# A change to a kernel

A Trainium2 kernel in Tile for eight cores. Each change is traced through the code before it is run; then its result is given, and at the end why.

## The inputs

From the reference program:

~~~python
kernel_name = 'mk_seq_postln_d1_jaxref_r4_e8e2b7'
~~~

The reference program's inputs, by name, type and shape, before any split over the cores:

~~~text
L0_attn_x: bfloat16 [8, 512, 256]
L0_attn_Wk: bfloat16 [256, 256]
L0_attn_Wq: bfloat16 [256, 256]
L0_attn_Wv: bfloat16 [256, 256]
L0_attn_Wo: bfloat16 [256, 256]
L0_attn_bo: bfloat16 [256]
L0_attn_kln_g: bfloat16 [16]
L0_attn_kln_b: bfloat16 [16]
L0_attn_qln_g: bfloat16 [16]
L0_attn_qln_b: bfloat16 [16]
L0_ffn_router_w: bfloat16 [8, 256]
L0_ffn_router_b: bfloat16 [8]
L0_ffn_temperature: bfloat16 [1]
L0_ffn_wg: bfloat16 [8, 256, 512]
L0_ffn_wp: bfloat16 [8, 256, 512]
L0_ffn_wo: bfloat16 [8, 512, 256]
~~~

## The kernel

This version passes the check below.

~~~python
import concourse.bass as bass
import concourse.tile as tile
from concourse import mybir
F32 = mybir.dt.float32
BF = mybir.dt.bfloat16
I32 = mybir.dt.int32
ALU = mybir.AluOpType
ACTF = mybir.ActivationFunctionType
AX = mybir.AxisListType
EPS = 1e-5
def input_shard_spec():
    return {"L0_attn_x": (("core_a", "core_b", "hbm"), None, None)}
def kernel(tc, ins, outs):
    nc = tc.nc
    out = outs[0]
    x_d = ins["L0_attn_x"]
    with (
        tc.sbuf_pool(name="const", bufs=1) as cp,
        tc.sbuf_pool(name="wts", bufs=1) as wp_,
        tc.sbuf_pool(name="act", bufs=1) as ap_,
        tc.sbuf_pool(name="work", bufs=3) as wk,
        tc.psum_pool(name="ps_s", bufs=2) as ps_s,
        tc.psum_pool(name="ps_a", bufs=1) as ps_a,
        tc.psum_pool(name="ps_m", bufs=1) as ps_m,
        tc.psum_pool(name="ps_o", bufs=2) as ps_o,
    ):
        nc.scalar.preload_act_table_set("natural_log_exp_and_others")
        x_tok = ap_.tile([128, 4, 256], BF, name="x_tok")
        Wsb = {n: wp_.tile([128, 2, 256], BF, name=f"sb_{n}") for n in ("Wk", "Wq", "Wv", "Wo")}
        def load_w(eng, n):
            eng.dma_start(out=Wsb[n][:], in_=ins["L0_attn_" + n].rearrange("(b p) e -> p b e", p=128))
        p4 = cp.tile([16, 4], BF, name="p4")
        def load_p(eng, i):
            n = ("qln_g", "qln_b", "kln_g", "kln_b")[i]
            eng.dma_start(out=p4[:, i:i + 1], in_=ins["L0_attn_" + n].rearrange("(d o) -> d o", o=1))
        for hf in range(2):
            nc.sync.dma_start(out=x_tok[:, 2 * hf:2 * hf + 2], in_=x_d[0, 256 * hf:256 * hf + 256].rearrange("(b p) e -> p b e", p=128))
        load_w(nc.scalar, "Wk")
        load_w(nc.scalar, "Wq")
        load_p(nc.sync, 0)
        load_p(nc.sync, 1)
        load_p(nc.scalar, 2)
        load_p(nc.scalar, 3)
        load_w(nc.sync, "Wv")
        load_w(nc.sync, "Wo")
        rwb = cp.tile([8, 256], BF, name="rwb")
        nc.sync.dma_start(out=rwb[:], in_=ins["L0_ffn_router_w"][:, :])
        bo_b = cp.tile([128, 256], BF, name="bo_b")
        nc.sync.dma_start(out=bo_b[:], in_=ins["L0_attn_bo"][:].partition_broadcast(128))
        rb_b = cp.tile([128, 8], BF, name="rb_b")
        nc.sync.dma_start(out=rb_b[:], in_=ins["L0_ffn_router_b"][:].partition_broadcast(128))
        tmp_b = cp.tile([128, 1], BF, name="tmp_b")
        nc.sync.dma_start(out=tmp_b[:], in_=ins["L0_ffn_temperature"][:].partition_broadcast(128))
        wg = [wp_.tile([128, 2, 2, 512], BF, name=f"wg{h}") for h in range(4)]
        wpj = [wp_.tile([128, 2, 2, 512], BF, name=f"wpj{h}") for h in range(4)]
        wo = [wp_.tile([128, 2, 4, 256], BF, name=f"wo{h}") for h in range(4)]
        for h in range(4):
            e = slice(2 * h, 2 * h + 2)
            nc.sync.dma_start(out=wg[h][:], in_=ins["L0_ffn_wg"][e].rearrange("e (k p) f -> p e k f", p=128))
        for h in range(4):
            e = slice(2 * h, 2 * h + 2)
            nc.sync.dma_start(out=wpj[h][:], in_=ins["L0_ffn_wp"][e].rearrange("e (k p) f -> p e k f", p=128))
            nc.sync.dma_start(out=wo[h][:], in_=ins["L0_ffn_wo"][e].rearrange("e (k p) f -> p e k f", p=128))
        ident = cp.tile([128, 128], BF, name="ident")
        nc.gpsimd.memset(ident[:], 0.0)
        nc.gpsimd.affine_select(out=ident[:], in_=ident[:], compare_op=ALU.not_equal, fill=1.0, base=0, pattern=[[-1, 128]], channel_multiplier=1)
        blk = cp.tile([128, 8, 16], BF, name="blk")
        nc.vector.memset(blk[:], 1.0 / 16)
        nc.gpsimd.affine_select(out=blk[:], in_=blk[:], compare_op=ALU.is_ge, fill=0.0, base=0, pattern=[[-16, 8], [0, 16]], channel_multiplier=1)
        nc.gpsimd.affine_select(out=blk[:], in_=blk[:], compare_op=ALU.is_ge, fill=0.0, base=15, pattern=[[16, 8], [0, 16]], channel_multiplier=-1)
        blk2 = blk[:].rearrange("p a b -> p (a b)")
        cen = cp.tile([128, 128], BF, name="cen")
        nc.vector.tensor_tensor(out=cen[:], in0=ident[:], in1=blk2, op=ALU.subtract)
        r16 = cp.tile([16, 8, 16], BF, name="r16")
        nc.vector.tensor_copy(r16[:], ident[0:16, 0:16].unsqueeze(1).to_broadcast([16, 8, 16]))
        epsc = cp.tile([128, 1], F32, name="epsc")
        nc.vector.memset(epsc[:], EPS)
        mhalf = cp.tile([128, 1], F32, name="mhalf")
        nc.vector.memset(mhalf[:], -0.5)
        onesf = cp.tile([128, 128], F32, name="onesf")
        nc.vector.memset(onesf[:], 1.0)
        va = ap_.tile([128, 4, 16, 17], BF, name="va")
        nc.gpsimd.memset(va[:], 1.0)
        e0 = cp.tile([128, 128], BF, name="e0")
        nc.gpsimd.memset(e0[:], 0.0)
        nc.gpsimd.memset(e0[0:1, :], 1.0)
        aTs = ap_.tile([128, 2, 512], BF, name="aTs")
        nc.gpsimd.memset(aTs[:], 0.0)
        identf = cp.tile([128, 128], F32, name="identf")
        nc.gpsimd.tensor_copy(identf[:], ident[:])
        xT = ap_.tile([128, 2, 512], BF, name="xT")
        WT = {n: wp_.tile([128, 2, 256], BF, name=f"T_{n}") for n in Wsb}
        def xT_part(k):
            pt = ps_a.tile([128, 512], BF, name="pt", tag="a")
            for b in range(4):
                nc.tensor.transpose(pt[:, b * 128:(b + 1) * 128], x_tok[:, b, k * 128:(k + 1) * 128], ident[:])
            (nc.scalar.copy if k else nc.vector.tensor_copy)(xT[:, k, :], pt[:])
        def wT_cen(n, cp_eng):
            pw = ps_m.tile([128, 512], F32, name="pw", tag="m")
            for k in range(2):
                for fb in range(2):
                    nc.tensor.matmul(pw[:, k * 256 + fb * 128:k * 256 + fb * 128 + 128], lhsT=Wsb[n][:, fb, k * 128:(k + 1) * 128], rhs=cen[:], start=True, stop=True, skip_group_check=True)
            cp_eng(WT[n][:].rearrange("p k f -> p (k f)"), pw[:])
        def wT_plain(n, cp_eng):
            pw = ps_m.tile([128, 512], BF, name="pwb", tag="m")
            for k in range(2):
                for fb in range(2):
                    nc.tensor.transpose(pw[:, k * 256 + fb * 128:k * 256 + fb * 128 + 128], Wsb[n][:, fb, k * 128:(k + 1) * 128], ident[:])
            cp_eng(WT[n][:].rearrange("p k f -> p (k f)"), pw[:])
        kT = [ap_.tile([128, 512], BF, name=f"kT{c}") for c in range(2)]
        qm = [ap_.tile([128, 4, 8, 128], BF, name=f"qm{c}") for c in range(2)]
        def qk_norm(t, n, c):
            pq = ps_s.tile([128, 2, 512], F32, name="pq", tag="s")
            for k in range(2):
                nc.tensor.matmul(pq[:, 0, :], lhsT=WT[n][:, k, c * 128:(c + 1) * 128], rhs=xT[:, k, :], start=(k == 0), stop=(k == 1))
            sq = wk.tile([128, 512], BF, name="sq")
            nc.scalar.activation(sq[:], pq[:, 0, :], ACTF.Square)
            nc.tensor.matmul(pq[:, 1, :], lhsT=blk2, rhs=sq[:], start=True, stop=True)
            rs = wk.tile([128, 512], F32, name="rs")
            nc.scalar.activation(rs[:], pq[:, 1, :], ACTF.Ln, bias=epsc[:])
            nc.scalar.activation(rs[:], rs[:], ACTF.Exp, scale=-0.5)
            qn = wk.tile([128, 512], BF, name="qn")
            nc.vector.tensor_tensor(out=qn[:], in0=pq[:, 0, :], in1=rs[:], op=ALU.mult)
            return qn
        def k_fin(c, kn):
            nc.vector.tensor_scalar(out=kT[c][:], in0=kn[:], scalar1=gb[:, 2:3], scalar2=gb[:, 3:4], op0=ALU.mult, op1=ALU.add)
        def q_fin(c, qn):
            qv = qn[:].rearrange("p (b i) -> p b i", b=4)
            for a in range(8):
                eng = nc.gpsimd if a in (3, 6, 7) else nc.vector
                eng.tensor_scalar(out=qm[c][:, :, a, :], in0=qv, scalar1=sc[:, a:a + 1], scalar2=bs[:, a:a + 1], op0=ALU.mult, op1=ALU.add)
        def v_part(b):
            pv = ps_a.tile([128, 256], F32, name="pv", tag="a")
            for k in range(2):
                nc.tensor.matmul(pv[:], lhsT=xT[:, k, b * 128:(b + 1) * 128], rhs=WT["Wv"][:, k, :], start=(k == 0), stop=(k == 1))
            (nc.vector.tensor_copy if b % 2 else nc.scalar.copy)(va[:, b, :, 0:16], pv[:].rearrange("p (h d) -> p h d", d=16))
        xT_part(0)
        xT_part(1)
        wT_cen("Wk", nc.vector.tensor_copy)
        wT_cen("Wq", nc.scalar.copy)
        gb = cp.tile([128, 4], F32, name="gb")
        pgb4 = ps_a.tile([128, 4], F32, name="pgb4", tag="a")
        nc.tensor.matmul(pgb4[:], lhsT=r16[:].rearrange("p a d -> p (a d)"), rhs=p4[:], start=True, stop=True)
        nc.vector.tensor_copy(gb[:], pgb4[:])
        sc = cp.tile([128, 8], F32, name="sc")
        bs = cp.tile([128, 8], F32, name="bs")
        nc.vector.tensor_scalar(out=sc[:], in0=blk[:, :, 0], scalar1=gb[:, 0:1], scalar2=None, op0=ALU.mult)
        nc.vector.tensor_scalar(out=bs[:], in0=blk[:, :, 0], scalar1=gb[:, 1:2], scalar2=None, op0=ALU.mult)
        kn = qk_norm(1, "Wk", 0)
        qn = qk_norm(0, "Wq", 0)
        k_fin(0, kn)
        q_fin(0, qn)
        wT_plain("Wv", nc.vector.tensor_copy)
        kn = qk_norm(1, "Wk", 1)
        qn = qk_norm(0, "Wq", 1)
        for b in range(4):
            v_part(b)
        k_fin(1, kn)
        q_fin(1, qn)
        wT_plain("Wo", nc.vector.tensor_copy)
        rwf = cp.tile([8, 256], F32, name="rwf")
        nc.gpsimd.tensor_copy(rwf[:], rwb[:])
        rwT = cp.tile([128, 2, 8], F32, name="rwT")
        itemp = cp.tile([128, 1], F32, name="itemp")
        nitemp = cp.tile([128, 1], F32, name="nitemp")
        rbt = cp.tile([128, 8], F32, name="rbt")
        srw = cp.tile([128, 8], F32, name="srw")
        def router_setup():
            prw = ps_a.tile([128, 2, 8], F32, name="prw", tag="a")
            for k in range(2):
                nc.tensor.transpose(prw[:, k, :], rwf[:, k * 128:(k + 1) * 128], identf[0:8, 0:8])
            nc.vector.tensor_copy(rwT[:], prw[:])
            psr = ps_a.tile([128, 8], F32, name="psr", tag="a")
            for k in range(2):
                nc.tensor.matmul(psr[:], lhsT=onesf[:], rhs=rwT[:, k, :], start=(k == 0), stop=(k == 1))
            nc.vector.tensor_copy(srw[:], psr[:])
            nc.vector.tensor_scalar(out=itemp[:], in0=tmp_b[:], scalar1=0.1, scalar2=None, op0=ALU.max)
            nc.vector.reciprocal(itemp[:], itemp[:])
            nc.vector.tensor_scalar(out=nitemp[:], in0=itemp[:], scalar1=-1.0, scalar2=None, op0=ALU.mult)
            nc.vector.tensor_scalar(out=rbt[:], in0=rb_b[:], scalar1=itemp[:], scalar2=None, op0=ALU.mult)
        x1 = ap_.tile([128, 4, 256], F32, name="x1")
        x1b = ap_.tile([128, 4, 256], BF, name="x1b")
        x1T = ap_.tile([128, 2, 512], BF, name="x1T")
        la = ap_.tile([128, 4, 8], F32, name="la")
        cm = ap_.tile([8, 4], F32, name="cm")
        IBS = (0, 1, 2, 3)
        banks = [(ib, cg, j) for ib in IBS for cg in range(4) for j in range(ib + 1)]
        units = [banks[i:i + 2] for i in range(0, len(banks), 2)]
        last_unit = {}
        for u, un in enumerate(units):
            for ib, cg, j in un:
                last_unit[ib, cg] = u
        Pt = {}
        def do_S(u):
            st = ps_s.tile([128, 2, 512], F32, name="st", tag="s")
            P = wk.tile([128, 2, 512], BF, name="P", tag="P", bufs=6)
            for i, (ib, cg, j) in enumerate(units[u]):
                c, hg = cg // 2, cg % 2
                nc.tensor.matmul(st[:, i, :], lhsT=kT[c][:, j * 128:(j + 1) * 128], rhs=qm[c][:, ib, 4 * hg:4 * hg + 4, :], start=True, stop=True)
            nc.scalar.activation(P[:], st[:], ACTF.Exp)
            for i, (ib, cg, j) in enumerate(units[u]):
                if j == ib:
                    pv = P[:, i, :].rearrange("p (h i) -> p h i", i=128)
                    nc.gpsimd.affine_select(out=pv, in_=pv, compare_op=ALU.is_ge, fill=0.0, base=0, pattern=[[0, 4], [1, 128]], channel_multiplier=-1)
                Pt[ib, cg, j] = P[:, i, :]
        po = {}
        def do_AV(ib, cg):
            if cg == 0:
                po[ib] = ps_o.tile([128, 16, 17], F32, name="po", tag="o")
            for a in range(4):
                h = 4 * cg + a
                for j in range(ib + 1):
                    nc.tensor.matmul(po[ib][:, h, :], lhsT=Pt[ib, cg, j][:, a * 128:(a + 1) * 128], rhs=va[:, j, h, :], start=(j == 0), stop=(j == ib), skip_group_check=True)
        ch = {}
        def ch0(ib):
            cs = slice(ib * 128, ib * 128 + 128)
            rc = wk.tile([128, 16], F32, name="rc")
            nc.vector.reciprocal(rc[:], po[ib][:, :, 16])
            at = wk.tile([128, 16, 16], BF, name="at")
            nc.vector.tensor_tensor(out=at[:], in0=po[ib][:, :, 0:16], in1=rc[:].unsqueeze(2).to_broadcast([128, 16, 16]), op=ALU.mult)
            py = ps_a.tile([128, 512], F32, name="py", tag="a")
            ch[ib, "py"] = py
            nc.tensor.matmul(py[:, 0:256], lhsT=ident[:], rhs=x_tok[:, ib, :], start=True, stop=False, skip_group_check=True)
            nc.tensor.matmul(py[:, 0:256], lhsT=ident[:], rhs=bo_b[:], start=False, stop=False, skip_group_check=True)
            for k in range(2):
                nc.tensor.matmul(py[:, 256 + k * 128:384 + k * 128], lhsT=ident[:], rhs=xT[:, k, cs], start=False, stop=False, skip_group_check=True)
                nc.tensor.matmul(py[:, 256 + k * 128:384 + k * 128], lhsT=bo_b[:, k * 128:(k + 1) * 128], rhs=e0[:], start=False, stop=False, skip_group_check=True)
            ch[ib, "at"] = at
        def ch1(ib):
            cs = slice(ib * 128, ib * 128 + 128)
            atv = ch[ib, "at"][:].rearrange("p h d -> p (h d)")
            pt = ps_o.tile([128, 2, 128], BF, name="ptt", tag="o")
            for k in range(2):
                nc.tensor.transpose(pt[:, k, :], atv[:, k * 128:(k + 1) * 128], ident[:])
            aT = wk.tile([128, 2, 128], BF, name="aT")
            nc.vector.tensor_tensor(out=aT[:], in0=pt[:], in1=aTs[:, :, cs], op=ALU.add)
            ch[ib, "aT"] = aT
        def ch2(ib):
            cs = slice(ib * 128, ib * 128 + 128)
            py, aT = ch[ib, "py"], ch[ib, "aT"]
            for k in range(2):
                for f in range(2):
                    nc.tensor.matmul(py[:, 256 + k * 128:384 + k * 128], lhsT=WT["Wo"][:, f, k * 128:(k + 1) * 128], rhs=aT[:, f, :], start=False, stop=(f == 1), skip_group_check=True)
            for f in range(2):
                nc.tensor.matmul(py[:, 0:256], lhsT=aT[:, f, :], rhs=WT["Wo"][:, f, :], start=False, stop=(f == 1), skip_group_check=True)
            yT = wk.tile([128, 2, 128], F32, name="yT")
            nc.scalar.copy(yT[:].rearrange("p k t -> p (k t)"), py[:, 256:512])
            ch[ib, "yT"] = yT
            st = wk.tile([128, 6], F32, name="bnst")
            nc.vector.bn_stats(out=st[:], in_=py[:, 0:256])
            mv = wk.tile([128, 2], F32, name="bnmv")
            nc.vector.bn_aggr(out=mv[:], in_=st[:])
            rs = wk.tile([128, 1], F32, name="bnrs")
            nc.vector.tensor_tensor(out=rs[:], in0=mv[:, 1:2], in1=epsc[:], op=ALU.add)
            nc.gpsimd.tensor_tensor(out=rs[:], in0=rs[:], in1=mhalf[:], op=ALU.pow)
            ch[ib, "mv"], ch[ib, "rs"] = mv, rs
        def ch3(ib):
            mv, rs, yT = ch[ib, "mv"], ch[ib, "rs"], ch[ib, "yT"]
            pr = ps_o.tile([128, 8], F32, name="pr", tag="o")
            for k in range(2):
                nc.tensor.matmul(pr[:], lhsT=yT[:, k, :], rhs=rwT[:, k, :], start=(k == 0), stop=(k == 1))
            nrs = wk.tile([128, 1], F32, name="nrs")
            nc.vector.tensor_tensor(out=nrs[:], in0=rs[:], in1=nitemp[:], op=ALU.mult)
            s0 = wk.tile([128, 8], F32, name="s0")
            nc.vector.scalar_tensor_tensor(out=s0[:], in0=srw[:], scalar=mv[:, 0:1], in1=pr[:], op0=ALU.mult, op1=ALU.subtract)
            s1 = wk.tile([128, 8], F32, name="s1")
            nc.vector.scalar_tensor_tensor(out=s1[:], in0=s0[:], scalar=nrs[:], in1=rbt[:], op0=ALU.mult, op1=ALU.add)
            mx = wk.tile([128, 1], F32, name="mx")
            nc.vector.tensor_reduce(out=mx[:], in_=s1[:], axis=AX.X, op=ALU.max, negate=True)
            ex = wk.tile([128, 8], F32, name="ex")
            es = wk.tile([128, 1], F32, name="es")
            nc.scalar.activation(ex[:], s1[:], ACTF.Exp, bias=mx[:], accum_out=es[:])
            nc.scalar.activation(es[:], es[:], ACTF.Ln)
            nc.vector.tensor_scalar(out=la[:, ib, :], in0=s1[:], scalar1=mx[:], scalar2=es[:], op0=ALU.add, op1=ALU.subtract)
            nc.vector.tensor_scalar(out=x1[:, ib, :], in0=ch[ib, "py"][:, 0:256], scalar1=mv[:, 0:1], scalar2=rs[:], op0=ALU.subtract, op1=ALU.mult)
            nc.gpsimd.tensor_copy(x1b[:, ib, :], x1[:, ib, :])
        def ch4(ib):
            cs = slice(ib * 128, ib * 128 + 128)
            pl = ps_o.tile([8, 128], F32, name="pl", tag="o")
            nc.tensor.transpose(pl[:], la[:, ib, :], identf[:])
            nc.vector.tensor_reduce(out=cm[:, ib:ib + 1], in_=pl[:], axis=AX.X, op=ALU.max)
            pt = ps_a.tile([128, 2, 128], BF, name="px1", tag="a")
            for k in range(2):
                nc.tensor.transpose(pt[:, k, :], x1b[:, ib, k * 128:(k + 1) * 128], ident[:])
            nc.vector.tensor_copy(x1T[:, :, cs], pt[:])
        rg = [ap_.tile([128, 8, 4, 128], BF, name=f"rg{b}") for b in range(4)]
        gq = []
        def g_mm(dst, b, e):
            for f in range(4):
                for k in range(2):
                    nc.tensor.matmul(dst[:, f * 128:(f + 1) * 128], lhsT=wg[e // 2][:, e % 2, k, f * 128:(f + 1) * 128], rhs=x1T[:, k, b * 128:b * 128 + 128], start=(k == 0), stop=(k == 1), skip_group_check=True)
        def g_one(b, e):
            pg = ps_m.tile([128, 512], F32, name="pg", tag="m")
            g_mm(pg, b, e)
            nc.vector.tensor_scalar(out=rg[b][:, e].rearrange("p f t -> p (f t)"), in0=pg[:], scalar1=0.0, scalar2=None, op0=ALU.max)
        def g_two(b, e):
            pg = ps_s.tile([128, 2, 512], F32, name="pg2", tag="s")
            g_mm(pg[:, 0], b, e)
            g_mm(pg[:, 1], b, e + 1)
            nc.scalar.activation(rg[b][:, e:e + 2].rearrange("p e f t -> p e (f t)"), pg[:], ACTF.Relu)
        def fill(n):
            while n > 0 and gq:
                b, e = gq[0]
                if n >= 2 and e % 2 == 0 and free_s[0] and turn[0] % 2 == 0:
                    g_two(b, e)
                    del gq[:2]
                    n -= 2
                else:
                    g_one(b, e)
                    del gq[0]
                    n -= 1
                turn[0] += 1
        free_s, turn = [False], [0]
        A = wk.tile([128, 4, 8], F32, name="A")
        G = wk.tile([128, 4, 8], BF, name="G")
        def row_sum():
            r = wk.tile([128, 4], F32, name="rsum")
            nc.vector.tensor_reduce(out=r[:], in_=A[:], axis=AX.X, op=ALU.add)
            return r
        def row_scale(r):
            nc.vector.reciprocal(r[:], r[:])
            nc.vector.tensor_tensor(out=A[:], in0=A[:], in1=r[:].unsqueeze(2).to_broadcast([128, 4, 8]), op=ALU.mult)
        def sink0():
            cmx = wk.tile([8, 1], F32, name="cmx")
            nc.vector.tensor_reduce(out=cmx[:], in_=cm[:], axis=AX.X, op=ALU.max)
            cmb = wk.tile([8, 128], F32, name="cmb")
            nc.vector.tensor_copy(cmb[:], cmx[:].to_broadcast([8, 128]))
            pc = ps_a.tile([128, 8], F32, name="pc", tag="a")
            nc.tensor.matmul(pc[:], lhsT=cmb[:], rhs=identf[0:8, 0:8], start=True, stop=True)
            nc.vector.tensor_tensor(out=la[:], in0=la[:], in1=pc[:].unsqueeze(1).to_broadcast([128, 4, 8]), op=ALU.subtract)
            nc.scalar.activation(A[:], la[:], ACTF.Exp)
        def sink_it(it):
            if it > 0:
                row_scale(row_sum())
            pcs = ps_a.tile([128, 8], F32, name="pcs", tag="a")
            for b in range(4):
                nc.tensor.matmul(pcs[:], lhsT=onesf[:], rhs=A[:, b, :], start=(b == 0), stop=(b == 3))
            rcs = wk.tile([128, 8], F32, name="rcs")
            nc.vector.reciprocal(rcs[:], pcs[:])
            nc.vector.tensor_tensor(out=A[:], in0=A[:], in1=rcs[:].unsqueeze(1).to_broadcast([128, 4, 8]), op=ALU.mult)
        def sink_end():
            r = row_sum()
            nc.vector.tensor_scalar(out=r[:], in0=r[:], scalar1=1e-8, scalar2=None, op0=ALU.add)
            row_scale(r)
            v8 = wk.tile([128, 4, 8], F32, name="v8")
            rep = wk.tile([128, 4, 8], F32, name="rep")
            vs = wk.tile([128, 4], F32, name="vs")
            for b in range(4):
                nc.vector.max(out=v8[:, b, :], in_=A[:, b, :])
            nc.vector.tensor_tensor(out=vs[:], in0=v8[:, :, 0], in1=v8[:, :, 1], op=ALU.add)
            nc.vector.tensor_scalar(out=vs[:], in0=vs[:], scalar1=1e-8, scalar2=None, op0=ALU.add)
            nc.vector.reciprocal(vs[:], vs[:])
            nc.vector.memset(v8[:, :, 2:8], -7.0)
            for b in range(4):
                nc.vector.match_replace(out=rep[:, b, :], in_to_replace=v8[:, b, :], in_values=A[:, b, :], imm_value=-1.0)
            nc.vector.tensor_scalar(out=rep[:], in0=rep[:], scalar1=0.0, scalar2=None, op0=ALU.is_lt)
            nc.vector.tensor_tensor(out=A[:], in0=A[:], in1=rep[:], op=ALU.mult)
            nc.vector.tensor_tensor(out=G[:], in0=A[:], in1=vs[:].unsqueeze(2).to_broadcast([128, 4, 8]), op=ALU.mult)
        xg = ap_.tile([128, 8, 2, 512], BF, name="xg")
        def gate_x(e):
            pgb = ps_a.tile([128, 512], F32, name="pgb", tag="a")
            for b in range(4):
                nc.tensor.matmul(pgb[:, b * 128:(b + 1) * 128], lhsT=G[:, b, e:e + 1].to_broadcast([128, 128]), rhs=ident[:], start=True, stop=True, skip_group_check=True)
            gbs = wk.tile([128, 512], BF, name="gbs")
            nc.scalar.copy(gbs[:], pgb[:])
            nc.vector.tensor_tensor(out=xg[:, e], in0=x1T[:], in1=gbs[:].unsqueeze(1).to_broadcast([128, 2, 512]), op=ALU.mult)
        hs = {}
        def p_two(b, e):
            pp = ps_s.tile([128, 2, 512], F32, name="pp", tag="s")
            for i in range(2):
                for f in range(4):
                    for k in range(2):
                        nc.tensor.matmul(pp[:, i, f * 128:(f + 1) * 128], lhsT=wpj[e // 2][:, i, k, f * 128:(f + 1) * 128], rhs=xg[:, e + i, k, b * 128:b * 128 + 128], start=(k == 0), stop=(k == 1), skip_group_check=True)
            h = wk.tile([128, 2, 4, 128], BF, name="h")
            nc.vector.tensor_tensor(out=h[:].rearrange("p e f t -> p e (f t)"), in0=rg[b][:, e:e + 2].rearrange("p e f t -> p e (f t)"), in1=pp[:], op=ALU.mult)
            hs[b, e] = h
        acc = {}
        fin = [ap_.tile([128, 256], BF, name=f"fin{b}") for b in range(4)]
        every = [ap_.tile([128, 8, 256], BF, name=f"every{b}") for b in range(4)]
        def down_two(b, e):
            if e == 0:
                acc[b] = ps_o.tile([128, 256], F32, name="acc", tag="o")
            for i in range(2):
                for f in range(4):
                    nc.tensor.matmul(acc[b][:], lhsT=hs[b, e][:, i, f, :], rhs=wo[e // 2][:, i, f, :], start=(e + i == 0 and f == 0), stop=(e + i == 7 and f == 3), skip_group_check=True)
        with tc.collective(replica_groups=[list(range(8))], shared_outs=[t[:] for t in every], sems=4) as cc:
            def finish_block(b):
                y = wk.tile([128, 256], F32, name="y2")
                nc.vector.scalar_tensor_tensor(out=y[:], in0=x1[:, b, :], scalar=2.0, in1=acc[b][:], op0=ALU.mult, op1=ALU.add)
                layernorm(nc, wk, y, fin[b][:], epsc, mhalf)
                cc.remote_dma_broadcast_einops(every[b][:], fin[b][:], remote_sem=cc.sems[b], repeat="R p f -> S p R f")
                cc.wait_inc(cc.sems[b], 16, acquire=[every[b][:]])
                nc.sync.dma_start(out=out[:, b * 128:(b + 1) * 128, :].rearrange("r p e -> p r e"), in_=every[b][:])
            with tc.manual_schedule(engines={mybir.EngineType.PE}):
                todo = {}
                def at_step(u, f, *a):
                    todo.setdefault(u, []).append((f, a))
                for (ib, cg), u in last_unit.items():
                    at_step(u + 2, do_AV, ib, cg)
                    if cg == 3:
                        at_step(u + 3, ch0, ib)
                        at_step(u + 3, ch1, ib)
                        at_step(u + 4, ch2, ib)
                        at_step(u + 5, ch3, ib)
                        at_step(u + 7, ch4, ib)
                        at_step(u + 8, gq.extend, [(ib, e) for e in range(8)])
                at_step(1, router_setup)
                n = len(units)
                for u in range(n + 8):
                    if u < n:
                        do_S(u)
                    else:
                        free_s[0] = True
                    for f, a in todo.get(u, ()):
                        f(*a)
                    fill(1 if u < n else 2)
                sink0()
                fill(2)
                for it in range(3):
                    sink_it(it)
                    fill(3)
                sink_end()
                fill(32)
                gate_x(0)
                gate_x(1)
                pend = None
                for b in range(4):
                    for e in range(0, 8, 2):
                        p_two(b, e)
                        if b == 0 and e < 6:
                            gate_x(e + 2)
                            gate_x(e + 3)
                        if pend:
                            down_two(*pend)
                            if pend[1] == 6:
                                finish_block(pend[0])
                        pend = (b, e)
                down_two(*pend)
                finish_block(3)
def layernorm(nc, wk, y, dst, epsc, mhalf):
    st = wk.tile([128, 6], F32, name="bnst")
    nc.vector.bn_stats(out=st[:], in_=y[:])
    mv = wk.tile([128, 2], F32, name="bnmv")
    nc.vector.bn_aggr(out=mv[:], in_=st[:])
    rs = wk.tile([128, 1], F32, name="bnrs")
    nc.vector.tensor_tensor(out=rs[:], in0=mv[:, 1:2], in1=epsc[:], op=ALU.add)
    nc.gpsimd.tensor_tensor(out=rs[:], in0=rs[:], in1=mhalf[:], op=ALU.pow)
    nc.vector.tensor_scalar(out=dst, in0=y[:], scalar1=mv[:, 0:1], scalar2=rs[:], op0=ALU.subtract, op1=ALU.mult)
~~~

## The check

Each version is built for the chip and then run in the instruction-level simulator with its race detector on. The run must end, and the outputs must be finite and agree with the reference within bounds. A version can fail by a data race, a semaphore race, a deadlock, NaN or inf, wrong values, a read of memory that it has not written, or a refusal by the build. The simulator fills memory that was never written with NaN and refuses most reads of bytes that still belong to an earlier tile. Tile gives a tile its slot at its first write; tiles of one tag take their slots in the order in which the code first writes them, while other ready work may be reordered; a deadlock over slots is found when the kernel is built. The race detector takes semaphore waits and drains, with what follows from them, as order. Queue order serves between TensorE's matmuls and transposes, except in the row-tile case below; on another engine it does not order a compute instruction's write after an earlier compute instruction's read, whatever the distance. It also counts as data races, when nothing orders them, two engines on one PSUM bank and 32-partition quadrant, reads included; two matmuls from different row tiles of one tiling mode into one bank and quadrant; and two Pool instructions in which different Q7 cores both read or both write the same 16 partitions, the cores being counted from each operand's start partition. A wait on an engine's compute instruction covers its earlier compute instructions. Most reads of SBUF or PSUM bytes last written under another tensor's name are refused, padding included.

## Change 1, to the kernel above

~~~diff
--- before.py
+++ after.py
@@ -23,6 +23,7 @@
         tc.psum_pool(name="ps_a", bufs=1) as ps_a,
         tc.psum_pool(name="ps_m", bufs=1) as ps_m,
         tc.psum_pool(name="ps_o", bufs=2) as ps_o,
+        tc.manual_schedule(engines={mybir.EngineType.PE, mybir.EngineType.DVE, mybir.EngineType.Activation, mybir.EngineType.Pool}),
     ):
         nc.scalar.preload_act_table_set("natural_log_exp_and_others")
         x_tok = ap_.tile([128, 4, 256], BF, name="x_tok")
@@ -61,46 +62,51 @@
             e = slice(2 * h, 2 * h + 2)
             nc.sync.dma_start(out=wpj[h][:], in_=ins["L0_ffn_wp"][e].rearrange("e (k p) f -> p e k f", p=128))
             nc.sync.dma_start(out=wo[h][:], in_=ins["L0_ffn_wo"][e].rearrange("e (k p) f -> p e k f", p=128))
+        warm = cp.tile([128, 512], BF, name="warm")
+        nc.vector.memset(warm[:], 0.0)
         ident = cp.tile([128, 128], BF, name="ident")
-        nc.gpsimd.memset(ident[:], 0.0)
-        nc.gpsimd.affine_select(out=ident[:], in_=ident[:], compare_op=ALU.not_equal, fill=1.0, base=0, pattern=[[-1, 128]], channel_multiplier=1)
+        nc.vector.memset(ident[:], 0.0)
         blk = cp.tile([128, 8, 16], BF, name="blk")
         nc.vector.memset(blk[:], 1.0 / 16)
+        nc.gpsimd.affine_select(out=ident[:], in_=ident[:], compare_op=ALU.not_equal, fill=1.0, base=0, pattern=[[-1, 128]], channel_multiplier=1)
         nc.gpsimd.affine_select(out=blk[:], in_=blk[:], compare_op=ALU.is_ge, fill=0.0, base=0, pattern=[[-16, 8], [0, 16]], channel_multiplier=1)
         nc.gpsimd.affine_select(out=blk[:], in_=blk[:], compare_op=ALU.is_ge, fill=0.0, base=15, pattern=[[16, 8], [0, 16]], channel_multiplier=-1)
         blk2 = blk[:].rearrange("p a b -> p (a b)")
+        epsc = cp.tile([128, 1], F32, name="epsc")
+        nc.vector.memset(epsc[:], EPS)
+        mhalf = cp.tile([128, 1], F32, name="mhalf")
+        nc.vector.memset(mhalf[:], -0.5)
+        va = ap_.tile([128, 4, 16, 17], BF, name="va")
+        nc.vector.memset(va[:, :, :, 16:17], 1.0)
+        onesf = cp.tile([128, 128], F32, name="onesf")
+        nc.vector.memset(onesf[:], 1.0)
+        e0 = cp.tile([128, 128], BF, name="e0")
+        nc.vector.memset(e0[:], 0.0)
+        nc.vector.memset(e0[0:1, :], 1.0)
         cen = cp.tile([128, 128], BF, name="cen")
         nc.vector.tensor_tensor(out=cen[:], in0=ident[:], in1=blk2, op=ALU.subtract)
         r16 = cp.tile([16, 8, 16], BF, name="r16")
         nc.vector.tensor_copy(r16[:], ident[0:16, 0:16].unsqueeze(1).to_broadcast([16, 8, 16]))
-        epsc = cp.tile([128, 1], F32, name="epsc")
-        nc.vector.memset(epsc[:], EPS)
-        mhalf = cp.tile([128, 1], F32, name="mhalf")
-        nc.vector.memset(mhalf[:], -0.5)
-        onesf = cp.tile([128, 128], F32, name="onesf")
-        nc.vector.memset(onesf[:], 1.0)
-        va = ap_.tile([128, 4, 16, 17], BF, name="va")
-        nc.gpsimd.memset(va[:], 1.0)
-        e0 = cp.tile([128, 128], BF, name="e0")
-        nc.gpsimd.memset(e0[:], 0.0)
-        nc.gpsimd.memset(e0[0:1, :], 1.0)
+        identf = cp.tile([128, 128], F32, name="identf")
+        nc.gpsimd.tensor_copy(identf[:], ident[:])
         aTs = ap_.tile([128, 2, 512], BF, name="aTs")
         nc.gpsimd.memset(aTs[:], 0.0)
-        identf = cp.tile([128, 128], F32, name="identf")
-        nc.gpsimd.tensor_copy(identf[:], ident[:])
         xT = ap_.tile([128, 2, 512], BF, name="xT")
         WT = {n: wp_.tile([128, 2, 256], BF, name=f"T_{n}") for n in Wsb}
+        pwarm = ps_o.tile([128, 512], F32, name="pwarm", tag="o")
+        for _ in range(5):
+            nc.tensor.matmul(pwarm[:], lhsT=warm[:, 0:128], rhs=warm[:], start=True, stop=True, skip_group_check=True)
         def xT_part(k):
             pt = ps_a.tile([128, 512], BF, name="pt", tag="a")
             for b in range(4):
                 nc.tensor.transpose(pt[:, b * 128:(b + 1) * 128], x_tok[:, b, k * 128:(k + 1) * 128], ident[:])
             (nc.scalar.copy if k else nc.vector.tensor_copy)(xT[:, k, :], pt[:])
-        def wT_cen(n, cp_eng):
+        def wT_cen(n):
             pw = ps_m.tile([128, 512], F32, name="pw", tag="m")
             for k in range(2):
                 for fb in range(2):
                     nc.tensor.matmul(pw[:, k * 256 + fb * 128:k * 256 + fb * 128 + 128], lhsT=Wsb[n][:, fb, k * 128:(k + 1) * 128], rhs=cen[:], start=True, stop=True, skip_group_check=True)
-            cp_eng(WT[n][:].rearrange("p k f -> p (k f)"), pw[:])
+            return pw
         def wT_plain(n, cp_eng):
             pw = ps_m.tile([128, 512], BF, name="pwb", tag="m")
             for k in range(2):
@@ -109,54 +115,81 @@
             cp_eng(WT[n][:].rearrange("p k f -> p (k f)"), pw[:])
         kT = [ap_.tile([128, 512], BF, name=f"kT{c}") for c in range(2)]
         qm = [ap_.tile([128, 4, 8, 128], BF, name=f"qm{c}") for c in range(2)]
-        def qk_norm(t, n, c):
-            pq = ps_s.tile([128, 2, 512], F32, name="pq", tag="s")
-            for k in range(2):
-                nc.tensor.matmul(pq[:, 0, :], lhsT=WT[n][:, k, c * 128:(c + 1) * 128], rhs=xT[:, k, :], start=(k == 0), stop=(k == 1))
+        nt = {}
+        def qk_mm(n, c, pq):
+            for k in range(2):
+                nc.tensor.matmul(pq, lhsT=WT[n][:, k, c * 128:(c + 1) * 128], rhs=xT[:, k, :], start=(k == 0), stop=(k == 1))
             sq = wk.tile([128, 512], BF, name="sq")
-            nc.scalar.activation(sq[:], pq[:, 0, :], ACTF.Square)
-            nc.tensor.matmul(pq[:, 1, :], lhsT=blk2, rhs=sq[:], start=True, stop=True)
+            nc.scalar.activation(sq[:], pq, ACTF.Square)
+            nt[n, c] = [pq, sq]
+        def qk_var(n, c, pv):
+            nc.tensor.matmul(pv, lhsT=blk2, rhs=nt[n, c][1][:], start=True, stop=True)
             rs = wk.tile([128, 512], F32, name="rs")
-            nc.scalar.activation(rs[:], pq[:, 1, :], ACTF.Ln, bias=epsc[:])
+            nc.scalar.activation(rs[:], pv, ACTF.Ln, bias=epsc[:])
             nc.scalar.activation(rs[:], rs[:], ACTF.Exp, scale=-0.5)
+            nt[n, c].append(rs)
+        def qk_mul(n, c):
+            pq, _, rs = nt[n, c]
             qn = wk.tile([128, 512], BF, name="qn")
-            nc.vector.tensor_tensor(out=qn[:], in0=pq[:, 0, :], in1=rs[:], op=ALU.mult)
-            return qn
-        def k_fin(c, kn):
-            nc.vector.tensor_scalar(out=kT[c][:], in0=kn[:], scalar1=gb[:, 2:3], scalar2=gb[:, 3:4], op0=ALU.mult, op1=ALU.add)
-        def q_fin(c, qn):
-            qv = qn[:].rearrange("p (b i) -> p b i", b=4)
-            for a in range(8):
-                eng = nc.gpsimd if a in (3, 6, 7) else nc.vector
+            nc.vector.tensor_tensor(out=qn[:], in0=pq, in1=rs[:], op=ALU.mult)
+            nt[n, c].append(qn)
+        def k_fin(c):
+            nc.vector.tensor_scalar(out=kT[c][:], in0=nt["Wk", c][3][:], scalar1=gb[:, 2:3], scalar2=gb[:, 3:4], op0=ALU.mult, op1=ALU.add)
+        def q_fin(c, heads, eng):
+            qv = nt["Wq", c][3][:].rearrange("p (b i) -> p b i", b=4)
+            for a in heads:
                 eng.tensor_scalar(out=qm[c][:, :, a, :], in0=qv, scalar1=sc[:, a:a + 1], scalar2=bs[:, a:a + 1], op0=ALU.mult, op1=ALU.add)
-        def v_part(b):
-            pv = ps_a.tile([128, 256], F32, name="pv", tag="a")
-            for k in range(2):
-                nc.tensor.matmul(pv[:], lhsT=xT[:, k, b * 128:(b + 1) * 128], rhs=WT["Wv"][:, k, :], start=(k == 0), stop=(k == 1))
-            (nc.vector.tensor_copy if b % 2 else nc.scalar.copy)(va[:, b, :, 0:16], pv[:].rearrange("p (h d) -> p h d", d=16))
+        def v_part(h):
+            pv = ps_s.tile([128, 2, 512], F32, name="pv", tag="s")
+            for i in range(2):
+                b = 2 * h + i
+                for k in range(2):
+                    nc.tensor.matmul(pv[:, i, 0:256], lhsT=xT[:, k, b * 128:(b + 1) * 128], rhs=WT["Wv"][:, k, :], start=(k == 0), stop=(k == 1))
+            nc.scalar.copy(va[:, 2 * h:2 * h + 2, :, 0:16], pv[:, :, 0:256].rearrange("p b (h d) -> p b h d", d=16))
+        gb = cp.tile([128, 4], F32, name="gb")
+        sc = cp.tile([128, 8], F32, name="sc")
+        bs = cp.tile([128, 8], F32, name="bs")
+        pw = wT_cen("Wk")
+        nc.vector.tensor_copy(WT["Wk"][:, 0, :], pw[:, 0:256])
+        nc.scalar.copy(WT["Wk"][:, 1, :], pw[:, 256:512])
         xT_part(0)
         xT_part(1)
-        wT_cen("Wk", nc.vector.tensor_copy)
-        wT_cen("Wq", nc.scalar.copy)
-        gb = cp.tile([128, 4], F32, name="gb")
+        pw = wT_cen("Wq")
+        nc.vector.tensor_copy(WT["Wq"][:, 0, :], pw[:, 0:256])
+        nc.scalar.copy(WT["Wq"][:, 1, :], pw[:, 256:512])
         pgb4 = ps_a.tile([128, 4], F32, name="pgb4", tag="a")
         nc.tensor.matmul(pgb4[:], lhsT=r16[:].rearrange("p a d -> p (a d)"), rhs=p4[:], start=True, stop=True)
+        pk0 = ps_s.tile([128, 2, 512], F32, name="pk0", tag="s")
+        pq0 = ps_s.tile([128, 2, 512], F32, name="pq0", tag="s")
+        qk_mm("Wk", 0, pk0[:, 0])
+        qk_mm("Wq", 0, pq0[:, 0])
         nc.vector.tensor_copy(gb[:], pgb4[:])
-        sc = cp.tile([128, 8], F32, name="sc")
-        bs = cp.tile([128, 8], F32, name="bs")
         nc.vector.tensor_scalar(out=sc[:], in0=blk[:, :, 0], scalar1=gb[:, 0:1], scalar2=None, op0=ALU.mult)
         nc.vector.tensor_scalar(out=bs[:], in0=blk[:, :, 0], scalar1=gb[:, 1:2], scalar2=None, op0=ALU.mult)
-        kn = qk_norm(1, "Wk", 0)
-        qn = qk_norm(0, "Wq", 0)
-        k_fin(0, kn)
-        q_fin(0, qn)
+        qk_var("Wk", 0, pk0[:, 1])
+        pk1 = ps_o.tile([128, 512], F32, name="pk1", tag="o")
+        qk_mm("Wk", 1, pk1[:])
+        qk_var("Wq", 0, pq0[:, 1])
+        pq1 = ps_a.tile([128, 512], F32, name="pq1", tag="a")
+        qk_mm("Wq", 1, pq1[:])
         wT_plain("Wv", nc.vector.tensor_copy)
-        kn = qk_norm(1, "Wk", 1)
-        qn = qk_norm(0, "Wq", 1)
-        for b in range(4):
-            v_part(b)
-        k_fin(1, kn)
-        q_fin(1, qn)
+        qk_mul("Wk", 0)
+        k_fin(0)
+        qk_mul("Wq", 0)
+        q_fin(0, (2, 3, 7), nc.gpsimd)
+        q_fin(0, (0, 1), nc.vector)
+        pkv = ps_o.tile([128, 512], F32, name="pkv", tag="o")
+        qk_var("Wk", 1, pkv[:])
+        v_part(0)
+        q_fin(0, (4, 5, 6), nc.vector)
+        qk_mul("Wk", 1)
+        pqv = ps_m.tile([128, 512], F32, name="pqv", tag="m")
+        qk_var("Wq", 1, pqv[:])
+        v_part(1)
+        k_fin(1)
+        qk_mul("Wq", 1)
+        q_fin(1, (2, 3, 7), nc.gpsimd)
+        q_fin(1, (0, 1, 4, 5, 6), nc.vector)
         wT_plain("Wo", nc.vector.tensor_copy)
         rwf = cp.tile([8, 256], F32, name="rwf")
         nc.gpsimd.tensor_copy(rwf[:], rwb[:])
@@ -183,7 +216,7 @@
         x1T = ap_.tile([128, 2, 512], BF, name="x1T")
         la = ap_.tile([128, 4, 8], F32, name="la")
         cm = ap_.tile([8, 4], F32, name="cm")
-        IBS = (0, 1, 2, 3)
+        IBS = (2, 0, 1, 3)
         banks = [(ib, cg, j) for ib in IBS for cg in range(4) for j in range(ib + 1)]
         units = [banks[i:i + 2] for i in range(0, len(banks), 2)]
         last_unit = {}
@@ -213,11 +246,13 @@
                     nc.tensor.matmul(po[ib][:, h, :], lhsT=Pt[ib, cg, j][:, a * 128:(a + 1) * 128], rhs=va[:, j, h, :], start=(j == 0), stop=(j == ib), skip_group_check=True)
         ch = {}
         def ch0(ib):
-            cs = slice(ib * 128, ib * 128 + 128)
             rc = wk.tile([128, 16], F32, name="rc")
             nc.vector.reciprocal(rc[:], po[ib][:, :, 16])
             at = wk.tile([128, 16, 16], BF, name="at")
             nc.vector.tensor_tensor(out=at[:], in0=po[ib][:, :, 0:16], in1=rc[:].unsqueeze(2).to_broadcast([128, 16, 16]), op=ALU.mult)
+            ch[ib, "at"] = at
+        def ch1(ib):
+            cs = slice(ib * 128, ib * 128 + 128)
             py = ps_a.tile([128, 512], F32, name="py", tag="a")
             ch[ib, "py"] = py
             nc.tensor.matmul(py[:, 0:256], lhsT=ident[:], rhs=x_tok[:, ib, :], start=True, stop=False, skip_group_check=True)
@@ -225,25 +260,21 @@
             for k in range(2):
                 nc.tensor.matmul(py[:, 256 + k * 128:384 + k * 128], lhsT=ident[:], rhs=xT[:, k, cs], start=False, stop=False, skip_group_check=True)
                 nc.tensor.matmul(py[:, 256 + k * 128:384 + k * 128], lhsT=bo_b[:, k * 128:(k + 1) * 128], rhs=e0[:], start=False, stop=False, skip_group_check=True)
-            ch[ib, "at"] = at
-        def ch1(ib):
-            cs = slice(ib * 128, ib * 128 + 128)
             atv = ch[ib, "at"][:].rearrange("p h d -> p (h d)")
-            pt = ps_o.tile([128, 2, 128], BF, name="ptt", tag="o")
+            pt = ps_m.tile([128, 2, 128], BF, name="ptt", tag="m")
             for k in range(2):
                 nc.tensor.transpose(pt[:, k, :], atv[:, k * 128:(k + 1) * 128], ident[:])
             aT = wk.tile([128, 2, 128], BF, name="aT")
             nc.vector.tensor_tensor(out=aT[:], in0=pt[:], in1=aTs[:, :, cs], op=ALU.add)
             ch[ib, "aT"] = aT
         def ch2(ib):
-            cs = slice(ib * 128, ib * 128 + 128)
             py, aT = ch[ib, "py"], ch[ib, "aT"]
             for k in range(2):
                 for f in range(2):
                     nc.tensor.matmul(py[:, 256 + k * 128:384 + k * 128], lhsT=WT["Wo"][:, f, k * 128:(k + 1) * 128], rhs=aT[:, f, :], start=False, stop=(f == 1), skip_group_check=True)
             for f in range(2):
                 nc.tensor.matmul(py[:, 0:256], lhsT=aT[:, f, :], rhs=WT["Wo"][:, f, :], start=False, stop=(f == 1), skip_group_check=True)
-            yT = wk.tile([128, 2, 128], F32, name="yT")
+            yT = wk.tile([128, 2, 128], F32, name="yT", bufs=2)
             nc.scalar.copy(yT[:].rearrange("p k t -> p (k t)"), py[:, 256:512])
             ch[ib, "yT"] = yT
             st = wk.tile([128, 6], F32, name="bnst")
@@ -256,33 +287,37 @@
             ch[ib, "mv"], ch[ib, "rs"] = mv, rs
         def ch3(ib):
             mv, rs, yT = ch[ib, "mv"], ch[ib, "rs"], ch[ib, "yT"]
-            pr = ps_o.tile([128, 8], F32, name="pr", tag="o")
+            pr = ps_m.tile([128, 8], F32, name="pr", tag="m")
             for k in range(2):
                 nc.tensor.matmul(pr[:], lhsT=yT[:, k, :], rhs=rwT[:, k, :], start=(k == 0), stop=(k == 1))
+            nc.vector.tensor_scalar(out=x1[:, ib, :], in0=ch[ib, "py"][:, 0:256], scalar1=mv[:, 0:1], scalar2=rs[:], op0=ALU.subtract, op1=ALU.mult)
+            nc.gpsimd.tensor_copy(x1b[:, ib, :], x1[:, ib, :])
+            s0 = wk.tile([128, 8], F32, name="s0")
+            nc.vector.scalar_tensor_tensor(out=s0[:], in0=srw[:], scalar=mv[:, 0:1], in1=pr[:], op0=ALU.mult, op1=ALU.subtract)
             nrs = wk.tile([128, 1], F32, name="nrs")
             nc.vector.tensor_tensor(out=nrs[:], in0=rs[:], in1=nitemp[:], op=ALU.mult)
-            s0 = wk.tile([128, 8], F32, name="s0")
-            nc.vector.scalar_tensor_tensor(out=s0[:], in0=srw[:], scalar=mv[:, 0:1], in1=pr[:], op0=ALU.mult, op1=ALU.subtract)
             s1 = wk.tile([128, 8], F32, name="s1")
             nc.vector.scalar_tensor_tensor(out=s1[:], in0=s0[:], scalar=nrs[:], in1=rbt[:], op0=ALU.mult, op1=ALU.add)
             mx = wk.tile([128, 1], F32, name="mx")
             nc.vector.tensor_reduce(out=mx[:], in_=s1[:], axis=AX.X, op=ALU.max, negate=True)
+            ch[ib, "s1"], ch[ib, "mx"] = s1, mx
+        def ch4(ib):
+            cs = slice(ib * 128, ib * 128 + 128)
             ex = wk.tile([128, 8], F32, name="ex")
             es = wk.tile([128, 1], F32, name="es")
-            nc.scalar.activation(ex[:], s1[:], ACTF.Exp, bias=mx[:], accum_out=es[:])
+            nc.scalar.activation(ex[:], ch[ib, "s1"][:], ACTF.Exp, bias=ch[ib, "mx"][:], accum_out=es[:])
             nc.scalar.activation(es[:], es[:], ACTF.Ln)
-            nc.vector.tensor_scalar(out=la[:, ib, :], in0=s1[:], scalar1=mx[:], scalar2=es[:], op0=ALU.add, op1=ALU.subtract)
-            nc.vector.tensor_scalar(out=x1[:, ib, :], in0=ch[ib, "py"][:, 0:256], scalar1=mv[:, 0:1], scalar2=rs[:], op0=ALU.subtract, op1=ALU.mult)
-            nc.gpsimd.tensor_copy(x1b[:, ib, :], x1[:, ib, :])
-        def ch4(ib):
-            cs = slice(ib * 128, ib * 128 + 128)
-            pl = ps_o.tile([8, 128], F32, name="pl", tag="o")
+            ch[ib, "es"] = es
+            pt = ps_a.tile([128, 2, 128], BF, name="px1", tag="a")
+            for k in range(2):
+                nc.tensor.transpose(pt[:, k, :], x1b[:, ib, k * 128:(k + 1) * 128], ident[:])
+            nc.vector.tensor_copy(x1T[:, :, cs], pt[:])
+        def ch5(ib):
+            nc.vector.tensor_scalar(out=la[:, ib, :], in0=ch[ib, "s1"][:], scalar1=ch[ib, "mx"][:], scalar2=ch[ib, "es"][:], op0=ALU.add, op1=ALU.subtract)
+        def ch6(ib):
+            pl = ps_m.tile([8, 128], F32, name="pl", tag="m")
             nc.tensor.transpose(pl[:], la[:, ib, :], identf[:])
             nc.vector.tensor_reduce(out=cm[:, ib:ib + 1], in_=pl[:], axis=AX.X, op=ALU.max)
-            pt = ps_a.tile([128, 2, 128], BF, name="px1", tag="a")
-            for k in range(2):
-                nc.tensor.transpose(pt[:, k, :], x1b[:, ib, k * 128:(k + 1) * 128], ident[:])
-            nc.vector.tensor_copy(x1T[:, :, cs], pt[:])
         rg = [ap_.tile([128, 8, 4, 128], BF, name=f"rg{b}") for b in range(4)]
         gq = []
         def g_mm(dst, b, e):
@@ -299,18 +334,16 @@
             g_mm(pg[:, 1], b, e + 1)
             nc.scalar.activation(rg[b][:, e:e + 2].rearrange("p e f t -> p e (f t)"), pg[:], ACTF.Relu)
         def fill(n):
-            while n > 0 and gq:
-                b, e = gq[0]
-                if n >= 2 and e % 2 == 0 and free_s[0] and turn[0] % 2 == 0:
+            for _ in range(n):
+                if not gq:
+                    return
+                b, e = gq.pop(0)
+                if late[0] and e % 2 == 0:
+                    gq.pop(0)
                     g_two(b, e)
-                    del gq[:2]
-                    n -= 2
                 else:
                     g_one(b, e)
-                    del gq[0]
-                    n -= 1
-                turn[0] += 1
-        free_s, turn = [False], [0]
+        late = [False]
         A = wk.tile([128, 4, 8], F32, name="A")
         G = wk.tile([128, 4, 8], BF, name="G")
         def row_sum():
@@ -361,7 +394,7 @@
             pgb = ps_a.tile([128, 512], F32, name="pgb", tag="a")
             for b in range(4):
                 nc.tensor.matmul(pgb[:, b * 128:(b + 1) * 128], lhsT=G[:, b, e:e + 1].to_broadcast([128, 128]), rhs=ident[:], start=True, stop=True, skip_group_check=True)
-            gbs = wk.tile([128, 512], BF, name="gbs")
+            gbs = wk.tile([128, 512], BF, name="gbs", bufs=2)
             nc.scalar.copy(gbs[:], pgb[:])
             nc.vector.tensor_tensor(out=xg[:, e], in0=x1T[:], in1=gbs[:].unsqueeze(1).to_broadcast([128, 2, 512]), op=ALU.mult)
         hs = {}
@@ -391,52 +424,55 @@
                 cc.remote_dma_broadcast_einops(every[b][:], fin[b][:], remote_sem=cc.sems[b], repeat="R p f -> S p R f")
                 cc.wait_inc(cc.sems[b], 16, acquire=[every[b][:]])
                 nc.sync.dma_start(out=out[:, b * 128:(b + 1) * 128, :].rearrange("r p e -> p r e"), in_=every[b][:])
-            with tc.manual_schedule(engines={mybir.EngineType.PE}):
-                todo = {}
-                def at_step(u, f, *a):
-                    todo.setdefault(u, []).append((f, a))
-                for (ib, cg), u in last_unit.items():
-                    at_step(u + 2, do_AV, ib, cg)
-                    if cg == 3:
-                        at_step(u + 3, ch0, ib)
-                        at_step(u + 3, ch1, ib)
-                        at_step(u + 4, ch2, ib)
-                        at_step(u + 5, ch3, ib)
-                        at_step(u + 7, ch4, ib)
-                        at_step(u + 8, gq.extend, [(ib, e) for e in range(8)])
-                at_step(1, router_setup)
-                n = len(units)
-                for u in range(n + 8):
-                    if u < n:
-                        do_S(u)
-                    else:
-                        free_s[0] = True
-                    for f, a in todo.get(u, ()):
-                        f(*a)
-                    fill(1 if u < n else 2)
-                sink0()
-                fill(2)
-                for it in range(3):
-                    sink_it(it)
-                    fill(3)
-                sink_end()
-                fill(32)
-                gate_x(0)
-                gate_x(1)
-                pend = None
-                for b in range(4):
-                    for e in range(0, 8, 2):
-                        p_two(b, e)
-                        if b == 0 and e < 6:
-                            gate_x(e + 2)
-                            gate_x(e + 3)
-                        if pend:
-                            down_two(*pend)
-                            if pend[1] == 6:
-                                finish_block(pend[0])
-                        pend = (b, e)
-                down_two(*pend)
-                finish_block(3)
+            todo = {}
+            def at_step(u, f, *a):
+                todo.setdefault(u, []).append((f, a))
+            n = len(units)
+            start = -9
+            for (ib, cg), u in last_unit.items():
+                at_step(u + 2, do_AV, ib, cg)
+                if cg == 3:
+                    start = max(u + 2, start + 5)
+                    for i, f in enumerate((ch0, ch1, ch2, None, ch3, ch4, ch5, ch6)):
+                        if f:
+                            at_step(start + i, f, ib)
+                    at_step(start + 6, gq.extend, [(ib, e) for e in range(8)])
+            at_step(2, router_setup)
+            for u in range(start + 9):
+                if u < n:
+                    do_S(u)
+                else:
+                    late[0] = True
+                for f, a in todo.get(u, ()):
+                    f(*a)
+                fill(1)
+            sink0()
+            fill(1)
+            for it in range(3):
+                sink_it(it)
+                fill(1)
+            sink_end()
+            fill(len(gq) // 2 - 2)
+            gate_x(0)
+            fill(1)
+            gate_x(1)
+            fill(1)
+            gate_x(2)
+            gate_x(3)
+            pend = None
+            for b in range(4):
+                for e in range(0, 8, 2):
+                    p_two(b, e)
+                    if b == 0 and e < 4:
+                        gate_x(e + 4)
+                        gate_x(e + 5)
+                    if pend:
+                        down_two(*pend)
+                        if pend[1] == 6:
+                            finish_block(pend[0])
+                    pend = (b, e)
+            down_two(*pend)
+            finish_block(3)
 def layernorm(nc, wk, y, dst, epsc, mhalf):
     st = wk.tile([128, 6], F32, name="bnst")
     nc.vector.bn_stats(out=st[:], in_=y[:])
~~~

### Trace

1. Hunks in order.
   - `tc.manual_schedule(engines={PE, DVE, Activation, Pool})` now wraps the whole kernel.
   - The constants move: `warm` is new, `ident` and `e0` are cleared on vector, and `va` gets ones only in column 16.
   - Five `pwarm` matmuls go to tag `o`.
   - The q/k phase is split into `qk_mm`, `qk_var` and `qk_mul`, over tags `s`, `o`, `a` and `m`. `v_part` takes two blocks in tag `s`.
   - `IBS` becomes (2, 0, 1, 3).
   - `ch0`..`ch4` become `ch0`..`ch6`; `ptt`, `pr` and `pl` go to tag `m`; `yT` and `gbs` get `bufs=2`.
   - `fill`, the step table and the gate order are rewritten.

2. Space. PSUM holds `s` 2x2 banks, `a` 1, `m` 1 and `o` 2, which is 8. In SBUF `warm` adds 1 KiB per partition, while `yT` and `gbs` each give back one 1 KiB slot. The sum falls.

3. Is any byte of `va` left unwritten? `memset(va[:, :, :, 16:17], 1.0)` covers column 16 of all 4x16 rows. `v_part(0)` writes blocks 0 and 1 and `v_part(1)` blocks 2 and 3, columns 0:16. All 17 columns are written before the first `do_AV`. The source `pv[:, :, 0:256]` contains only matmul outputs, and block i sits in bank i with its own start. The operand has a partition dim and three free dims. Nothing is unwritten.

4. Constants. `ident` is cleared on DVE and then selected on Pool; `blk` likewise; `cen` and `r16` come after both. `e0` is cleared, then its row 0 is set. `identf` follows `ident` on Pool. No name is read before its write.

5. One bank, two engines. `nc.vector.tensor_copy(WT["Wk"][:, 0, :], pw[:, 0:256])` and `nc.scalar.copy(..., pw[:, 256:512])` read one bank. The Trainium skill on PSUM counts reads against reads as a collision. Here both go through one tile, `pw`, and Tile serializes any same-bank pair of two engines within a tensor. `Square` against `qk_mul` on `pq` falls to the same rule. The collision does not arise.

6. Can program order now lock over slots in the q/k phase?
   - Tag `s`: `pk0`, `pq0`, `pv(0)`, `pv(1)`. `pv(0)` needs `qk_mul("Wk", 0)`, which DVE reaches after the `Wv` copy; `pv(1)` needs `qk_mul("Wq", 0)`. Both precede in the code, and neither depends on `v_part`.
   - Tag `o`: `pwarm`, `pk1`, `pkv`. `pkv` takes `pwarm`'s slot, which has no readers. `po[2]` then takes `pkv`'s slot, freed by the `Ln` of `qk_var("Wk", 1)`.
   - Tag `a`: `pt`, `pt`, `pgb4`, `pq1`, then `prw`. `pq1` needs the `gb` copy, which precedes; `prw` needs `qk_mul("Wq", 1)`, which precedes.
   - Tag `m`: `pw`, `pw`, `pwb`, `pqv`, `pwb`. Each one's readers come before the next writer; the `Ln` on `pqv` precedes the `Wo` transposes.

7. Work tags of three slots in that phase. The fourth `sq` (Wq, 1) needs the first freed by `qk_var("Wk", 0)`, which is earlier on PE. The fourth `rs` needs `qk_mul("Wk", 0)`, and the fourth `qn` needs `k_fin(0)`; both are earlier. In `nt` the list grows to `[pq, sq, rs, qn]`; `pq, _, rs = nt[n, c]` runs while it has three entries, and `[3]` is read after the append. Heads (2,3,7), (0,1), (4,5,6) make eight for c=0, and (2,3,7) with (0,1,4,5,6) make eight for c=1.

8. Step table by hand. Banks: ib2 12, ib0 4, ib1 8, ib3 16, so units 0-5, 6-7, 8-11, 12-19 and n=20. Last units with cg=3 are 5, 7, 11, 19. Starts: max(7,-4)=7, max(9,12)=12, max(13,17)=17, max(21,22)=22. The loop runs u=0..30; `ch6(3)` falls on 29, so it is included.

9. `po` slots. `po[2]` is first written at step 3 and freed at 7. `po[0]` is written at 8 and freed at 12. `po[1]`, written at 10, takes `po[2]`'s slot; `po[3]`, written at 15, takes the slot freed at 12. The first `acc` follows `ch0(1)` at 17. Is `P` held too long? Unit 3 holds (2,2,0) and (2,2,1), read at 6; unit 12 is read at 15; unit u+6 is therefore always later.

10. Tag `a` in the loop. `py(2)` is written at 8 and last read by `x1` in `ch3` at 11; `px1(2)` comes at 12, before `py(0)` at 13. The middle trip: `py(0)` 13-16, `px1(0)` 17, `py(1)` 18. The last: `py(3)` 23-26, `px1(3)` 27, then `pc`. `router_setup` at step 2 finishes with `psr` before 8. Tag `m`: `ptt`, `pr`, `pl` and `pg` are each drained by the DVE instruction that follows in the same call. These DVE readers do not wait on later PE work.

11. Does DVE or Pool order close a ring? In `ch2` DVE makes `rs`, Pool raises it with `pow`, and `ch3` reads it two steps on. `x1` then precedes `x1b` on Pool, which precedes the `ch4` transposes. The `affine_select` of each `do_S` waits only on its `Exp`. `s1`, `mx` and `es` live from start+4 to start+6, so at most two are alive in three slots.

12. `fill`. `gq` is extended at 13, 18, 23 and 28, after `x1T` of that block at 12, 17, 22 and 27. Steps 13-19 take ib2 e=0..6 singly. At u=20 `late` is set, and e=7 is odd, so `g_one`. Steps 21-24 take ib0 in pairs, 25-28 ib1, 29 ib3 (0,1). Step 30 also fills, taking (2,3); `sink0`'s fill takes (4,5), and the first `sink_it` takes (6,7). Then `len(gq) // 2 - 2` is -2 and the range is empty. All 32 `rg` parts are written.

13. Gates. `gate_x` 0-3 come before the loop, 4 and 5 after `p_two(0,0)`, 6 and 7 after `p_two(0,2)`, ahead of their readers at e=4 and e=6. `acc[b+1]` uses the other `o` slot.

14. Exchange. Per block the broadcast is written before its wait in every core's program, so even a wait held on Pool before the next block's `pow` has its senders ahead of it. How the collective places its own signals is not printed.

15. Numbers. `py` keeps one `start=True` as the first matmul in its bank, with the rest accumulating, now wholly in `ch1` and `ch2`. `la`, `cm` and `A` are indexed by ib, so the new block order leaves the values alone.

16. Forecast: no fault found. The riskiest new access is `pv` in tag `s` under fixed order, closed by `qk_mul("Wk", 0)` and `qk_mul("Wq", 0)` standing before it in the code. The remaining doubt is the collective under a Pool order fixed by hand. The version is expected to pass.

Verdict before the run: it passes the check (chance of passing: 85 in 100).

### Result

The version passed the check.

## Why change 1 passed

A near version deadlocked:

~~~text
concourse.bass_interp.DeadlockException: Deadlock detected!
Tile py_545 (needed by I-546, InstMatmult from kernel.py::258) is waiting for a slot of tag 'a' of pool 'ps_a' (bufs=1); all of that tag's slots are held by py_485.
If the tiles on a line above must be live at the same time, raise bufs= for their tag or give some of them another tag.
Core 0, ins I-547, InstMatmult from kernel.py::259 deadlocked waiting for instruction I-546, InstMatmult from kernel.py::258 to start in instruction I-547
Core 0, ins I-548, InstMatmult from kernel.py::261 deadlocked waiting for instruction I-547, InstMatmult from kernel.py::259 to start in instruction I-548
[cut]
~~~

From that version to this one (the hunks that bear on the fault; 3 others are left out):

~~~diff
--- before.py
+++ after.py
@@ -429,13 +429,15 @@
                 todo.setdefault(u, []).append((f, a))
             n = len(units)
+            start = -9
             for (ib, cg), u in last_unit.items():
                 at_step(u + 2, do_AV, ib, cg)
                 if cg == 3:
+                    start = max(u + 2, start + 5)
                     for i, f in enumerate((ch0, ch1, ch2, None, ch3, ch4, ch5, ch6)):
                         if f:
-                            at_step(u + 2 + i, f, ib)
-                    at_step(u + 8, gq.extend, [(ib, e) for e in range(8)])
+                            at_step(start + i, f, ib)
+                    at_step(start + 6, gq.extend, [(ib, e) for e in range(8)])
             at_step(2, router_setup)
-            for u in range(n + 9):
+            for u in range(start + 9):
                 if u < n:
                     do_S(u)
~~~

The likeliest break is tag `a`, one slot under fixed order. `py` is first written in `ch1` and last read by the `x1` line of `ch3`.

`start = max(u + 2, start + 5)` gives starts 7, 12, 17, 22. `py` of block 2 lives over steps 8 to 11, `px1` takes the slot at 12, and the next `py` comes at 13. Later blocks repeat this spacing.

The near version placed calls at `u + 2 + i`, so starts were 7, 9, 13, 21. `ch1(0)` then fell on step 10, before `ch3(2)` on 11. The message says `py_545` waits for the slot held by `py_485`. Line 258 is the first `py` matmul, and only these two blocks overlap that way, so the pair is likely blocks 0 and 2.

The ring, read from the code: I-546 waits for `x1` of block 2. On DVE that stands behind `aT` of block 0, which needs transposes queued on PE behind I-546. That `x1` runs on DVE alone and stands after that `aT` in its fixed order, so the slot cannot free itself.

The deciding rule, from the code and the message: with one slot and hand-fixed order, the old tile's last reader must come before the new tile's first write when that reader waits, directly or through its engine's fixed order, on that write or on work queued behind it. Tile finds the ring while building, so the near version gives no program for a chip.

The trace in hindsight. Step 10 decided it: "`py(2)` is written at 8 and last read by `x1` in `ch3` at 11", with the next `py` at 13; step 8's starts recount correctly. Step 11 is false in "`s1`, `mx` and `es` live from start+4": `es` is first written in `ch4`, at start+5. With starts at least 5 apart, at most one block's set is alive. Step 16 names `pv` in tag `s` as the riskiest access, while the near run failed on `py` in tag `a`. Step 14 rests on unprinted collective code and a supposed Pool wait. As used here `cc.wait_inc` executes nothing and holds no engine; the output DMA waits through `acquire=`. The pass settles that doubt for the simulator.

To carry over. When a change fixes the order of several engines by hand and staggers chained stages over a one-slot PSUM tag, tabulate each tile's first write and last read by step, and check that the next tile's first write comes after that read.
